# Transposed per-row mask sums in `edge_masks`: column-tiled PE accumulation, a bf16 split of the four quarter sums, and a second matmul that adds them up

A Trainium2 kernel in raw Bass, reviewed for correctness before it was run.

## The reference

~~~python
import numpy as np
import jax
import jax.numpy as jnp
def _softmax(x, axis=-1):
    return jax.nn.softmax(x, axis=axis)
def _gelu(x):
    return jax.nn.gelu(x, approximate=True)
def _silu(x):
    return jax.nn.silu(x)
def _sigmoid(x):
    return jax.nn.sigmoid(x)
def _layernorm(x, axis=-1, eps=1e-05):
    m = jnp.mean(x, axis=axis, keepdims=True)
    v = jnp.var(x, axis=axis, keepdims=True)
    return (x - m) / jnp.sqrt(v + eps)
def _scatter_add(tgt, idx, src, axis=0):
    return tgt.at[idx].add(src)
def _segment_sum(src, seg, n):
    return jax.ops.segment_sum(src, seg, n)
kernel_name = 'mk_gnn_preln_d2_gnn_r8_7bb3ac'
def setup_inputs(seed: int=0):
    np.random.seed(seed)
    _w = jnp.asarray
    def _rec_inputs():
        import jax
        import jax.numpy as jnp
        _gk = jax.random.key(seed)
        x = -0.000202 + 1 * jax.random.normal(jax.random.fold_in(_gk, 1), (6250, 64), jnp.float32)
        src = jax.random.randint(jax.random.fold_in(_gk, 2), (200000,), 0, 6250, jnp.int32)
        dst = jax.random.randint(jax.random.fold_in(_gk, 3), (200000,), 0, 6250, jnp.int32)
        _o = jnp.argsort(dst, stable=True)
        src = src[_o]
        dst = dst[_o]
        return (x, src, dst)
    x, src, dst = _rec_inputs()
    def _L0_gnn_setup():
        import jax, jax.numpy as jnp
        import numpy as np
        key = jax.random.key(seed)
        k1, k2, k3 = jax.random.split(key, 3)
        N, E, D = (12500, 156250, 64)
        feat = jax.random.normal(k1, (N, D), dtype=jnp.float32)
        src = jax.random.randint(k2, (E,), 0, N, dtype=jnp.int32)
        dst = jax.random.randint(k3, (E,), 0, N, dtype=jnp.int32)
        return {'feat': feat, 'src': src, 'dst': dst, 'n_nodes': N}
    _L0_gnn_all = _L0_gnn_setup()
    _L0_gnn_in = {k: v for k, v in _L0_gnn_all.items() if k in ()}
    del _L0_gnn_all
    def _L1_gnn_setup():
        import jax, jax.numpy as jnp
        import numpy as np
        N_NODES = 12500
        N_EDGES = 150000
        HID = 64
        N_LAYERS = 3
        GAMMA = -0.45
        ZETA = 1.05
        key = jax.random.key(seed)
        ks = jax.random.split(key, 8)
        s = 0.05
        return {'features': jax.random.normal(ks[0], (N_NODES, HID), jnp.float32), 'nb_W': jax.random.normal(ks[1], (N_LAYERS, HID, HID), jnp.float32) * s, 'nb_b': jnp.zeros((N_LAYERS, HID), jnp.float32), 'self_W': jax.random.normal(ks[2], (N_LAYERS, HID, HID), jnp.float32) * s, 'self_b': jnp.zeros((N_LAYERS, HID), jnp.float32), 'att1_W': jax.random.normal(ks[3], (N_LAYERS, 2 * HID, HID), jnp.float32) * s, 'att1_b': jnp.zeros((N_LAYERS, HID), jnp.float32), 'att2_W': jax.random.normal(ks[4], (N_LAYERS, HID, 1), jnp.float32) * s, 'att2_b': jnp.zeros((N_LAYERS, 1), jnp.float32), 'row': jax.random.randint(ks[5], (N_EDGES,), 0, N_NODES, jnp.int32), 'col': jax.random.randint(ks[6], (N_EDGES,), 0, N_NODES, jnp.int32)}
    _L1_gnn_all = _L1_gnn_setup()
    _L1_gnn_in = {k: v for k, v in _L1_gnn_all.items() if k in ('nb_W', 'nb_b', 'self_W', 'self_b', 'att1_W', 'att1_b', 'att2_W', 'att2_b')}
    del _L1_gnn_all
    return {'x': x, 'src': src, 'dst': dst, 'L1_gnn_nb_W': _L1_gnn_in['nb_W'], 'L1_gnn_nb_b': _L1_gnn_in['nb_b'], 'L1_gnn_self_W': _L1_gnn_in['self_W'], 'L1_gnn_self_b': _L1_gnn_in['self_b'], 'L1_gnn_att1_W': _L1_gnn_in['att1_W'], 'L1_gnn_att1_b': _L1_gnn_in['att1_b'], 'L1_gnn_att2_W': _L1_gnn_in['att2_W'], 'L1_gnn_att2_b': _L1_gnn_in['att2_b']}
def reference(x, src, dst, L1_gnn_nb_W, L1_gnn_nb_b, L1_gnn_self_W, L1_gnn_self_b, L1_gnn_att1_W, L1_gnn_att1_b, L1_gnn_att2_W, L1_gnn_att2_b):
    import jax
    import jax.numpy as jnp
    def _L0_gnn_ref(feat, src, dst, n_nodes):
        import jax, jax.numpy as jnp
        import numpy as np
        messages = feat[src]
        out = jax.ops.segment_sum(messages, dst, num_segments=n_nodes)
        return out
    def _L1_gnn_ref(features, nb_W, nb_b, self_W, self_b, att1_W, att1_b, att2_W, att2_b, row, col):
        import jax, jax.numpy as jnp
        import numpy as np
        N_NODES = 12500
        N_EDGES = 150000
        HID = 64
        N_LAYERS = 3
        GAMMA = -0.45
        ZETA = 1.05
        n = features.shape[0]
        x = features
        out = features
        for l in range(N_LAYERS):
            f1 = jax.nn.relu(x[row] @ nb_W[l] + nb_b[l])
            f2 = jax.nn.relu(x[col] @ self_W[l] + self_b[l])
            h = jax.nn.relu(jnp.concatenate([f1, f2], axis=1) @ att1_W[l] + att1_b[l])
            log_alpha = (h @ att2_W[l] + att2_b[l])[:, 0]
            mask = jnp.clip(jax.nn.sigmoid(log_alpha) * (ZETA - GAMMA) + GAMMA, 0.0, 1.0)
            rowsum = jax.ops.segment_sum(mask, row, num_segments=n) + 1e-06
            d_inv_sqrt = jnp.clip(rowsum ** (-0.5), 0.0, 10.0)
            vals = mask * d_inv_sqrt[row] * d_inv_sqrt[col]
            x = jax.ops.segment_sum(vals[:, None] * x[col], row, num_segments=n)
            out = out + x
        return out
    h = jnp.maximum(_layernorm(x, axis=-1), 0.0)
    x = x + _L0_gnn_ref(h, src, dst, 6250)
    h = jnp.maximum(_layernorm(x, axis=-1), 0.0)
    x = x + _L1_gnn_ref(h, L1_gnn_nb_W, L1_gnn_nb_b, L1_gnn_self_W, L1_gnn_self_b, L1_gnn_att1_W, L1_gnn_att1_b, L1_gnn_att2_W, L1_gnn_att2_b, src, dst)
    return x
_drawn_inputs = setup_inputs
def setup_inputs(seed=0):
    import zlib
    import numpy as np
    out = dict(_drawn_inputs(seed))
    spreads = {'L1_gnn_nb_b': (0.0, 0.8),
     'L1_gnn_self_b': (0.0, 0.8),
     'L1_gnn_att1_b': (0.0, 0.8),
     'L1_gnn_att2_b': (0.0, 0.8)}
    factors = {'L1_gnn_nb_W': 8.0, 'L1_gnn_self_W': 8.0, 'L1_gnn_att1_W': 8.0, 'L1_gnn_att2_W': 8.0}
    for name, (base, spread) in spreads.items():
        noise = np.random.default_rng([zlib.crc32(name.encode()), seed]).standard_normal(out[name].shape)
        drawn = base * np.exp(spread * noise) if base else spread * noise
        out[name] = jnp.asarray(drawn.astype(out[name].dtype))
    for name, factor in factors.items():
        out[name] = (out[name] * factor).astype(out[name].dtype)
    return out
~~~

## The kernel before

This version passed the check below.

Parts that the change does not touch are left out, as marked.

~~~python
import concourse.bass as bass
from concourse import mybir
from contextlib import ExitStack, contextmanager
F32 = mybir.dt.float32
BF16 = mybir.dt.bfloat16
FP8 = mybir.dt.float8e4
I32 = mybir.dt.int32
U8 = mybir.dt.uint8
ALU = mybir.AluOpType
ACT = mybir.ActivationFunctionType
X = mybir.AxisListType.X
P = 128
PARTS = 3
CH = 8
HOT = 56
COLS = 6
GROUPS = 6
WIN = COLS * GROUPS
BLOCK_KEY = 64
RANK0 = 8
GAMMA, ZETA = -0.45, 1.05
EPS_LN, EPS_SUM, D_MAX = 1e-5, 1e-6, 10.0
# ... lines 23 to 38 left out
def phase(nc, names, again=False):
    with ExitStack() as st:
        sems = {n: st.enter_context(nc.semaphore(n)) for n in names.split()}
# ... lines 42 to 78 left out
def allocate(nc, k, st):
    def sb(name, shape, dt):
        return st.enter_context(nc.sbuf_tensor(name, shape, dt))
# ... lines 82 to 107 left out
    k.spill_sems = {n: st.enter_context(nc.semaphore("spill_" + n)) for n in names.split()}
def allocate_sort(nc, k, st):
    def sb(name, shape, dt):
        return st.enter_context(nc.sbuf_tensor(name, shape, dt))
# ... lines 112 to 149 left out
def load_inputs(nc, k, src, dst, x):
# ... lines 151 to 155 left out
    with ExitStack() as st:
        def sb(name, shape, dt):
            return st.enter_context(nc.sbuf_tensor(name, shape, dt))
# ... lines 159 to 165 left out
        turn_ps = [[st.enter_context(nc.psum_tensor(f"end_ps{e}_{i}", [P, 4, P], F32)) for i in range(-(-tiles // 4))]
                   for e in range(2)]
        with phase(nc, "padded loaded rows_padded rows_loaded converted turned taken counted step") as (s, block):
# ... lines 169 to 200 left out
            def _(dve):
# ... lines 202 to 214 left out
                for e, ends in enumerate((k.srci, k.dsti)):
# ... lines 216 to 220 left out
                    move.then_inc(s["taken"], 1)
                    dve.wait_ge(s["taken"], e + 1)
                    step(nc.vector.tensor_single_scalar(blk[e][:, :], ends[:, :], 7, ALU.logical_shift_right))
                    inner = raw_f[e][:, :, :].rearrange("p j q -> p (j q)")[:, 0:k.NT].bitcast(I32)
# ... lines 225 to 235 left out
def sort_edges(nc, k):
    NB, NBP, HALF = k.NB, k.NBP, k.HALF
    with ExitStack() as st:
        def sb(name, shape, dt):
            return st.enter_context(nc.sbuf_tensor(name, shape, dt))
        def ps(name, shape, dt=F32):
            return st.enter_context(nc.psum_tensor(name, shape, dt))
# ... lines 243 to 263 left out
        with phase(nc, "passed keyed placed blocks_wide places_wide hot_ready twins_ready values_ready prefixed prefix_ready "
# ... lines 265 to 268 left out
            def _(pool):
                def fetch_key(c, b):
                    at = bass.ds(pool.value_load(k.starts[0:1, bass.ds(c, 1)]), WIN)
                    pool.tensor_tensor(local[:, b, :], k.key[:, at], k.bases[:, bass.ds(c, 1)].to_broadcast([P, WIN]),
                                       ALU.subtract).then_inc(s["keyed"], 1)
                def fetch_places(c, b):
                    at = bass.ds(pool.value_load(k.starts[0:1, bass.ds(c, 1)]), WIN)
                    pool.tensor_copy(place_w[:, b, :, :], k.place1[:, :, at]).then_inc(s["placed"], 1)
                def note_spills(c, b, step):
                    wait_count(pool, s, s["ranks_wide"], c + 3)
# ... lines 279 to 304 left out
            def _(pe):
# ... lines 306 to 308 left out
                def count_sooner(c, b):
                    pe.wait_ge(s["hot_ready"], c + 3)
                    pe.wait_ge(s["prefix_ready"], c + 1)
                    hold_waits(pe, s)
                    for a in range(COLS):
                        nc.tensor.matmul(sooner_ps[b][:, :, :], k.later[:, :], hot[:, b, a, :, :],
# ... lines 315 to 321 left out
                def add_ranks(c, b):
                    pe.wait_ge(s["folded"], c + 3)
                    pe.wait_ge(s["twins_ready"], c + 3)
                    pe.wait_ge(s["ranks_wide"], c + 1)
                    hold_waits(pe, s)
                    for n in range(NBP // 2):
                        nc.tensor.matmul(rank_ps[b][:, :], k.identb[:, :], folded[:, :, n], start=n == 0, stop=False,
# ... lines 329 to 334 left out
                def scatter(c, b):
                    pe.wait_ge(s["values_ready"], c + 3)
                    pe.wait_ge(s["spread"], c + 3)
                    pe.wait_ge(s["bins_ready"], c + 1)
                    hold_waits(pe, s)
                    for w in range(WIN):
                        last = nc.tensor.matmul(bins_ps[b][:, :], value[:, b, w, :], spread[:, w, :],
# ... lines 342 to 352 left out
            def _(act):
                for name in ("blocks_wide", "places_wide", "prefix_ready", "ranks_wide", "bins_ready"):
                    act.sem_inc(s[name], 2)
                def widen_blocks(c, b):
                    act.wait_ge(s["keyed"], c + 3)
                    act.wait_ge(s["hot_ready"], c + 2)
                    nc.scalar.activation(block_wide[:, :, :], local[:, b, :].unsqueeze(2).to_broadcast([P, WIN, NBP]),
                                         ACT.Copy).then_inc(s["blocks_wide"], 1)
                def widen_places(c, b):
                    act.wait_ge(s["placed"], c + 3)
                    act.wait_ge(s["values_ready"], c + 2)
                    nc.scalar.activation(place_wide[:, :, :], place_w[:, b, 0, :].unsqueeze(2).to_broadcast([P, WIN, NBP]),
                                         ACT.Copy).then_inc(s["places_wide"], 1)
                def take_prefix(c, b):
                    act.wait_ge(s["prefixed"], c + 3)
                    act.wait_ge(s["picked"], c + 1)
                    nc.scalar.activation(sooner[:, b, :, :], sooner_ps[b][:, :, :], ACT.Relu, bias=k.rank0[:, 0:1]).then_inc(s["prefix_ready"], 1)
                def take_bins(c, b, nth):
                    act.wait_ge(s["scattered"], c + 3)
                    act.wait_ge(stored[b], nth * 16)
                    nc.scalar.activation(bins[:, b, :], bins_ps[b][:, :], ACT.Copy).then_inc(s["bins_ready"], 1)
                def row(c, b, nth, first):
                    act.wait_ge(s["ranked"], c + 3)
# ... lines 376 to 378 left out
                    nc.scalar.activation(rank_wide[:, b, :, :], rank_ps[b][:, :].unsqueeze(2).to_broadcast([P, WIN, P]),
                                         ACT.Copy).then_inc(s["ranks_wide"], 1)
                    take_prefix(c + 1, 1 - b)
                    widen_blocks(c + 2, b)
# ... lines 383 to 404 left out
            def _(dve):
# ... lines 406 to 429 left out
                def pick_ranks(c, b):
# ... lines 431 to 437 left out
                    nc.vector.tensor_tensor(folded[:, :, :], picked_cols[:, :, 0:NBP // 2], picked_cols[:, :, NBP // 2:NBP],
                                            ALU.add).then_inc(s["folded"], 1)
                def spread_out(c, b):
                    dve.wait_ge(s["ranks_wide"], c + 3)
# ... lines 442 to 473 left out
def normalise(k, s, step, rows, h, centred):
# ... lines 475 to 482 left out
    step(dve.tensor_reduce(k.var[:, :], h, X, ALU.add))
    dve.tensor_scalar(k.var[:, :], k.var[:, :], 1.0 / k.D, EPS_LN, ALU.mult, ALU.add).then_inc(s["value_ready"], 1)
    inverse_root(s, step, k.var[:, :], k.root[:, :], k.inv[:, :], k.mean[:, :])
    step(dve.tensor_tensor(centred, centred, wide(k.inv), ALU.mult))
# ... lines 487 to 494 left out
def count_spills(nc, k):
    spans = [(a, min(a + 512, k.NT)) for a in range(0, k.NT, 512)]
    with ExitStack() as st:
        col_ps = [st.enter_context(nc.psum_tensor(f"col_ps{i}", [P, 512], F32)) for i in range(len(spans))]
        all_f = st.enter_context(nc.sbuf_tensor("all_f", [1, len(spans)], F32))
        with phase(nc, "summed step") as (s, block):
            @block.tensor
            def _(pe):
                for i, (a, z) in enumerate(spans):
                    last = nc.tensor.matmul(col_ps[i][:, 0:z - a], k.ones[:, :], k.spill[:, a:z], start=True, stop=True)
                last.then_inc(s["summed"], 1)
            @block.vector
            def _(dve):
                step = Chain(dve, s["step"])
                dve.wait_ge(s["summed"], 1)
                for i, (a, z) in enumerate(spans):
                    dve.tensor_copy(k.col_spills[:, a:z], col_ps[i][0:1, 0:z - a])
# ... lines 512 to 515 left out
def spilled_edges(nc, k, stored, gathers, by, acc, width, stage):
    NB, D = k.NB, k.D
# ... lines 518 to 534 left out
def spilled_column(nc, k, t, gathers, by, acc, width, stage, group, n):
    NB, D = k.NB, k.D
    with ExitStack() as st:
        def sb(name, shape, dt):
            return st.enter_context(nc.sbuf_tensor(name + "_" + stage, shape, dt))
# ... lines 540 to 547 left out
        total_ps = [st.enter_context(nc.psum_tensor(f"sp_ps{i}_{stage}", [P, group, width], F32)) for i in range(n)]
        with spill_phase(nc, k) as (s, block):
# ... lines 550 to 570 left out
            def _(dve):
# ... lines 572 to 584 left out
                if stage == "masks":
                    step(dve.tensor_tensor(row[:, 0, :], row[:, 0, :], row[:, 1, :], ALU.add))
                    step(dve.scalar_tensor_tensor(row[:, 0, :], row[:, 0, :], 0.0, k.w3[:, :], ALU.max, ALU.mult))
                    dve.tensor_reduce(logit[:, :], row[:, 0, :], X, ALU.add).then_inc(s["multiplied"], 1)
                    dve.wait_ge(s["multiplied"], 2)
                    step(dve.tensor_scalar(logit[:, :], logit[:, :], ZETA - GAMMA, GAMMA, ALU.mult, ALU.add))
# ... lines 591 to 600 left out
                dve.sem_inc(s["placed"], 1)
                dve.wait_ge(s["multiplied"], summed)
                for i in range(n):
                    part, share = acc[:, i * group:(i + 1) * group, :], total_ps[i][:, :, :]
# ... lines 605 to 610 left out
def build_and_sum(nc, k):
    NB, G, NG, D = k.NB, k.G, k.NG, k.D
    Q = NB * NG
    WORDS = P // 4
    with ExitStack() as st:
        def sb(name, shape, dt):
            return st.enter_context(nc.sbuf_tensor(name, shape, dt))
        def ps(name, shape, dt=F32):
            return st.enter_context(nc.psum_tensor(name, shape, dt))
# ... lines 620 to 627 left out
        with phase(nc, "passed hotT turned hot_ready counted counts_ready "
# ... lines 629 to 643 left out
            def _(sp):
                def row(r, b, nth, first):
                    for g in range(NG):
# ... lines 647 to 649 left out
                        sp.dma_start(k.hot_dram[bass.ds(r, 1), :, g, :, :].rearrange("r p a b -> (r p) a b"),
                                     hot[:, g, 0:3, :]).then_inc(stored[g], 16)
                each_row(sp, NB, row)
                for g in range(NG):
                    sp.wait_ge(stored[g], 16 * NB)
            @block.tensor
            def _(pe):
                def turn(r, g, b, first):
# ... lines 658 to 661 left out
                    elif g > 1:
                        pe.wait_ge(s["hot_ready"], g - 1)
                    hold_waits(pe, s)
                    for end in range(2):
                        for j in range(G):
# ... lines 667 to 670 left out
                def count(q, g, b, first=False):
                    if not (first and g == 0):
                        pe.wait_ge(s["counts_ready"], q)
                    pe.wait_ge(s["hot_ready"], q + 1)
                    hold_waits(pe, s)
                    for j in range(G):
                        last = nc.tensor.matmul(cnt_ps[:, j, :], hot[:, g, 2, j * P:(j + 1) * P].bitcast(FP8),
                                                hot[:, g, 3, j * P:(j + 1) * P].bitcast(FP8), start=True, stop=True)
                    last.then_inc(s["counted"], 1)
                def add_up(q, r, g, b):
                    pe.wait_ge(s["counts_ready"], q + 1)
                    pe.wait_ge(s["rows_ready"], r + 1)
                    pe.wait_ge(s["added"], q + 1)
                    for j in range(G):
                        for part in range(PARTS):
                            last = nc.tensor.matmul(sum_ps[:, j, :], counts[:, (b + g) % 2, j, :],
                                                    rows[:, b, part * D:(part + 1) * D],
                                                    start=part == 0, stop=part == PARTS - 1)
                    last.then_inc(s["summed"], 1)
                def row(r, b, nth, first):
                    for g in range(NG):
# ... lines 692 to 705 left out
            def _(act):
# ... lines 707 to 710 left out
                def row(r, b, nth, first):
                    for g in range(NG):
# ... lines 713 to 716 left out
                        nc.scalar.activation(hot[:, g, 2:4, :].rearrange("p a e -> p (a e)").bitcast(I32),
                                             word_ps[(b + g) % 2][:, :, :, :].rearrange("p a j w -> p (a j w)"),
                                             ACT.Copy).then_inc(s["hot_ready"], 1)
                        if g == 0:
                            nc.scalar.activation(rows[:, b, :].rearrange("p (a d) -> p a d", d=D),
                                                 k.table_s[:, bass.ds(r, 1), :, :].rearrange("p r a d -> p (r a) d"),
                                                 ACT.Copy).then_inc(s["rows_ready"], 1)
                        if g >= 1:
                            take_counts(r * NG + g - 1, g - 1, b)
# ... lines 726 to 730 left out
            def _(dve):
# ... lines 732 to 734 left out
                def add_in(q, g):
                    dve.wait_ge(s["summed"], q + 1)
                    dve.tensor_tensor(sums[:, g * G:(g + 1) * G, :], sums[:, g * G:(g + 1) * G, :], sum_ps[:, :, :],
                                      ALU.add).then_inc(s["added"], 1)
                def row(r, b, nth, first):
                    for g in range(NG):
# ... lines 741 to 744 left out
                                          float(HOT), ALU.is_equal, ALU.mult).then_inc(s["hotT"], 1)
                        if g >= 3:
                            add_in(r * NG + g - 3, g - 3)
                        elif not first:
                            add_in(r * NG + g - 3, NG + g - 3)
                each_row(dve, NB, row)
                for back in (3, 2, 1):
                    add_in(Q - back, NG - back)
                dve.wait_ge(s["added"], Q + 1)
def second_table(nc, k):
    with phase(nc, "value_ready root_ready step") as (s, block):
        block.scalar(sqrt_on_act(nc, k, s))
        @block.vector
        def _(dve):
            step = Chain(dve, s["step"])
            step(dve.tensor_tensor(nodes(k, k.res), nodes(k, k.res), k.one, ALU.add))
            normalise(k, s, step, nodes(k, k.res), nodes(k, k.cur), k.one)
def allocate_layers(nc, k, st):
    def sb(name, shape, dt):
        return st.enter_context(nc.sbuf_tensor(name, shape, dt))
    k.w1 = sb("w1", [k.D, 2 * k.D], F32)
    k.b1 = sb("b1", [2 * k.D, 1], F32)
    k.w2 = sb("w2", [2 * k.D, 2 * k.D], F32)
    k.b2 = sb("b2", [P, 2 * k.D], F32)
    k.w3 = sb("w3", [P, k.D], F32)
    k.b3 = sb("b3", [P, 1], F32)
    k.mask = sb("mask", [P, k.NB * k.NB], F32)
    k.sums = sb("sums", [P, k.NB], F32)
def node_products(nc, k, l, w):
    D, NB, BLK = k.D, k.NB, 4
    spans = [(a, min(a + BLK, NB)) for a in range(0, NB, BLK)]
    n = len(spans)
    with ExitStack() as st:
        def sb(name, shape, dt):
            return st.enter_context(nc.sbuf_tensor(name, shape, dt))
        def ps(name, shape, dt=F32):
            return st.enter_context(nc.psum_tensor(name, shape, dt))
        curT = sb("curT", [D, 2, BLK * P], F32)
        hid = sb("hid", [2 * D, 2, BLK * P], F32)
        rest = sb("rest", [P, 4, BLK, 2 * D], F32)
        turn_ps = [ps(f"turn_ps{i}", [D, BLK * P]) for i in range(2)]
        hid_ps = [ps(f"hid_ps{i}", [2 * D, BLK * P]) for i in range(2)]
        att_ps = [ps(f"att_ps{i}", [P, BLK, 2 * D]) for i in range(2)]
        with phase(nc, "cleared weights turned curT_ready hidden hid_ready attended taken first_ready rest_ready second_ready third_ready res_added", again=True) as (s, block):
            @block.sync
            def _(sp):
                def col(a):
                    return a[bass.ds(l, 1), :].rearrange("o d -> d o")
                at = bass.ds(l, 1)
                loads = [
                    (k.w1[:, 0:D], w.nb_w[at, :, :].rearrange("o a b -> (o a) b")),
                    (k.w1[:, D:2 * D], w.self_w[at, :, :].rearrange("o a b -> (o a) b")),
                    (k.b1[0:D, :], col(w.nb_b)), (k.b1[D:2 * D, :], col(w.self_b)),
                    (k.b2[:, D:2 * D], w.att1_b[at, :].rearrange("o d -> (o d)").partition_broadcast(P)),
                    (k.w3[:, :], w.att2_w[at, :, :].rearrange("o d x -> (o d x)").partition_broadcast(P)),
# ... lines 800 to 809 left out
            def _(pe):
# ... lines 811 to 819 left out
                def hide(m):
# ... lines 821 to 824 left out
                    nc.tensor.matmul(hid_ps[m % 2][:, 0:(z - a) * P], k.w1[:, :], curT[:, m % 2, 0:(z - a) * P],
                                     start=True, stop=True).then_inc(s["hidden"], 1)
                def attend(m):
                    a, z = spans[m]
                    pe.wait_ge(s["hid_ready"], m + 1)
                    if m >= 2:
                        pe.wait_ge(s["taken"], m - 1)
                    for j in range(z - a):
                        last = nc.tensor.matmul(att_ps[m % 2][:, j, :], hid[:, m % 2, j * P:(j + 1) * P], k.w2[:, :],
# ... lines 834 to 844 left out
            def _(act):
# ... lines 846 to 853 left out
                for m in range(n + 1):
                    if m < n:
# ... lines 856 to 859 left out
                        nc.scalar.activation(curT[:, m % 2, 0:(z - a) * P], turn_ps[m % 2][:, 0:(z - a) * P],
                                             ACT.Copy).then_inc(s["curT_ready"], 1)
                    if m >= 1:
                        relu(m - 1)
            @block.gpsimd
            def _(pool):
                pool.tensor_tensor(k.res[:, :], k.res[:, :], k.cur[:, :], ALU.add).then_inc(s["res_added"], 1)
                for m, (a, z) in enumerate(spans):
                    pool.wait_ge(s["first_ready"], m + 1)
                    if m >= 4:
                        pool.wait_ge(s["third_ready"], m - 3)
                    pool.tensor_tensor(rest[:, m % 4, 0:z - a, :], k.both[:, a:z, :], k.table[:, a:z, 0, :],
                                       ALU.subtract).then_inc(s["rest_ready"], 1)
                pool.wait_ge(s["res_added"], 1)
            @block.vector
            def _(dve):
                dve.memset(k.b2[:, 0:D], 0.0)
                dve.memset(k.w2[:, :], 0.0).then_inc(s["cleared"], 1)
                dve.wait_ge(s["cleared"], 1)
                dve.wait_ge(s["weights"], 16 * 9)
                for m in range(n + 1):
                    if m < n:
                        a, z = spans[m]
                        dve.wait_ge(s["attended"], m + 1)
                        dve.tensor_tensor(k.both[:, a:z, :], att_ps[m % 2][:, 0:z - a, :],
                                          k.b2[:, :].unsqueeze(1).to_broadcast([P, z - a, 2 * D]), ALU.add)\
                            .then_inc(s["taken"], 1)
                    if m >= 1:
                        u, v = spans[m - 1]
                        left = rest[:, (m - 1) % 4, 0:v - u, :]
                        dve.wait_ge(s["rest_ready"], m)
                        dve.tensor_copy(k.table[:, u:v, 1, :], left).then_inc(s["second_ready"], 1)
                    if m < n:
                        dve.wait_ge(s["taken"], m + 1)
                        dve.tensor_copy(k.table[:, a:z, 0, :], k.both[:, a:z, :]).then_inc(s["first_ready"], 1)
                    if m >= 1:
                        dve.wait_ge(s["second_ready"], m)
                        dve.tensor_tensor(k.table[:, u:v, 2, :], left, k.table[:, u:v, 1, :], ALU.subtract)\
                            .then_inc(s["third_ready"], 1)
                dve.wait_ge(s["third_ready"], n)
def edge_masks(nc, k):
    NB, G, NG, D = k.NB, k.G, k.NG, k.D
    SUMS_AT = max(0, NG - 2)
    with ExitStack() as st:
        def sb(name, shape, dt):
            return st.enter_context(nc.sbuf_tensor(name, shape, dt))
        def ps(name, shape, dt=F32):
            return st.enter_context(nc.psum_tensor(name, shape, dt))
        hotT = sb("hotT_a", [P, 2, NG, 2, G * P], U8)
        hot = sb("hot_a", [P, 2, NG, G * P], U8)
        rows = sb("rows_a", [P, 2, PARTS * D], BF16)
        weighed = sb("weighed", [P, 2, G, D], F32)
        logit = sb("logit", [P, 2, NB], F32)
        gate = sb("gate", [P, 2, NB], F32)
        fresh = sb("fresh", [P, NB], F32)
        parts = sb("parts", [P, NB, PARTS], BF16)
        pre_ps = [ps(f"pre_ps{g}", [P, 8, D]) for g in range(NG)]
        total_ps = ps("total_ps", [P, 512])
        sems = " ".join([f"in{b}_{g}" for b in range(2) for g in range(NG)] + ["src_in0", "src_in1"])
        with phase(nc, "passed rows_ready gathered weigh logits gated parts_ready summed taken step pool_step "
                       + sems, again=True) as (s, block):
            loaded = [[s[f"in{b}_{g}"] for g in range(NG)] for b in range(2)]
            src_loaded = [s["src_in0"], s["src_in1"]]
            @block.sync
            def _(sp):
                def row(r, b, nth, first):
                    tiles = k.hot_dram[bass.ds(r, 1), :, :, :, :].rearrange("r p g a b -> (r p) g a b")
                    for g in range(NG):
                        if not first:
                            wait_count(sp, s, s["gathered"], (r - 1) * NG + g + 1)
                        sp.dma_start(hotT[:, b, g, :, :], tiles[:, g, 0:2, :]).then_inc(loaded[b][g], 16)
                    wait_count(sp, s, s["summed"], r + 1)
                    sp.dma_start(hot[:, b, :, :], tiles[:, :, 2, :]).then_inc(src_loaded[b], 16)
                each_row(sp, NB, row)
            @block.tensor
            def _(pe):
                pe.sem_inc(s["summed"], 2)
                pe.sem_inc(s["gathered"], NG)
                def gather(q, r, g, b, nth):
                    pe.wait_ge(loaded[b][g], nth * 16)
                    pe.wait_ge(s["weigh"], q + 1)
                    if g == 0:
                        pe.wait_ge(s["rows_ready"], r + 1)
                    hold_waits(pe, s)
                    for j in range(G):
                        d = (g * G + j)
                        for end in range(2):
                            for part in range(PARTS):
                                table = rows[:, b, part * D:(part + 1) * D] if end == 0 else k.table_d[:, d, part, :]
                                last = nc.tensor.matmul(pre_ps[g][:, j, :], hotT[:, b, g, end, j * P:(j + 1) * P].bitcast(FP8),
                                                        table, start=end + part == 0, stop=end == 1 and part == 2)
                    last.then_inc(s["gathered"], 1)
                def sum_masks(r, b, nth):
                    pe.wait_ge(src_loaded[b], nth * 16)
                    pe.wait_ge(s["parts_ready"], r + 1)
                    pe.wait_ge(s["taken"], r + 1)
                    hold_waits(pe, s)
                    for g in range(NG):
                        for j in range(G):
                            t = g * G + j
                            last = nc.tensor.matmul(total_ps[:, 0:PARTS], hot[:, b, g, j * P:(j + 1) * P].bitcast(FP8),
                                                    parts[:, t, :], start=t == 0, stop=t == NB - 1)
                    last.then_inc(s["summed"], 1)
                def row(r, b, nth, first):
                    for g in range(NG):
                        gather(r * NG + g, r, g, b, nth)
                        if g == SUMS_AT and not first:
                            sum_masks(r - 1, 1 - b, nth if b == 1 else nth - 1)
                each_row(pe, NB, row)
                sum_masks(NB - 1, 0, NB // 2 + 1)
            @block.scalar
            def _(act):
                def gates(r, b):
                    act.wait_ge(s["logits"], r * NG + NG)
                    nc.scalar.activation(gate[:, b, :], logit[:, b, :], ACT.Sigmoid, bias=k.b3[:, 0:1])\
                        .then_inc(s["gated"], 1)
                def row(r, b, nth, first):
                    if not first:
                        act.wait_ge(s["gathered"], r * NG)
                    nc.scalar.activation(rows[:, b, :].rearrange("p (a d) -> p a d", d=D),
                                         k.table_s[:, bass.ds(r, 1), :, :].rearrange("p r a d -> p (r a) d"),
                                         ACT.Copy).then_inc(s["rows_ready"], 1)
                    if not first:
                        gates(r - 1, 1 - b)
                each_row(act, NB, row)
                gates(NB - 1, 0)
            @block.gpsimd
            def _(pool):
                def row(r, b, nth, first):
                    pool.sem_clear(s["pool_step"])
                    step = Chain(pool, s["pool_step"])
                    wait_count(pool, s, s["gated"], r + 1)
                    step(pool.tensor_scalar(fresh[:, :], gate[:, b, :], ZETA - GAMMA, GAMMA, ALU.mult, ALU.add))
                    step(pool.tensor_scalar(fresh[:, :], fresh[:, :], 0.0, 1.0, ALU.max, ALU.min))
                    pool.tensor_copy(k.mask[:, bass.ds(r * NB, NB)], fresh[:, :])
                    step(pool.tensor_copy(parts[:, :, 0], fresh[:, :]))
                    step(pool.tensor_tensor(fresh[:, :], fresh[:, :], parts[:, :, 0], ALU.subtract))
                    step(pool.tensor_copy(parts[:, :, 1], fresh[:, :]))
                    step(pool.tensor_tensor(fresh[:, :], fresh[:, :], parts[:, :, 1], ALU.subtract))
                    step(pool.tensor_copy(parts[:, :, 2], fresh[:, :]))
                    pool.sem_inc(s["parts_ready"], 1)
                each_row(pool, NB, row)
            @block.vector
            def _(dve):
                dve.sem_inc(s["weigh"], NG)
                dve.sem_inc(s["taken"], 1)
                def reduce(q, g, b):
                    dve.wait_ge(s["weigh"], q + NG + 1)
                    dve.tensor_reduce(logit[:, b, g * G:(g + 1) * G], weighed[:, (b + g) % 2, :, :], X, ALU.add)\
                        .then_inc(s["logits"], 1)
                def take(r, b):
                    dve.wait_ge(s["summed"], r + 3)
                    dve.tensor_reduce(k.sums[:, bass.ds(r, 1)], total_ps[:, 0:PARTS], X, ALU.add).then_inc(s["taken"], 1)
                def row(r, b, nth, first):
                    for g in range(NG):
                        q = r * NG + g
                        if not (first and g < 2):
                            dve.wait_ge(s["logits"], q - 1)
                        dve.wait_ge(s["gathered"], q + NG + 1)
                        dve.scalar_tensor_tensor(weighed[:, (b + g) % 2, :, :], pre_ps[g][:, 0:G, :], 0.0,
                                                 k.w3[:, :].unsqueeze(1).to_broadcast([P, G, D]),
                                                 ALU.max, ALU.mult).then_inc(s["weigh"], 1)
                        if g >= 1:
                            reduce(q - 1, g - 1, b)
                        elif not first:
                            reduce(q - 1, NG - 1, 1 - b)
                    if not first:
                        take(r - 1, 1 - b)
                each_row(dve, NB, row)
                reduce(NB * NG - 1, NG - 1, 0)
                take(NB - 1, 0)
                dve.wait_ge(s["taken"], NB + 1)
def scale_rows(nc, k):
    with phase(nc, "value_ready root_ready step", again=True) as (s, block):
        block.scalar(sqrt_on_act(nc, k, s))
        @block.vector
        def _(dve):
            step = Chain(dve, s["step"])
            dve.tensor_scalar(k.var[:, :], k.sums[:, :], EPS_SUM, None, ALU.add).then_inc(s["value_ready"], 1)
            inverse_root(s, step, k.var[:, :], k.root[:, :], k.inv[:, :], k.mean[:, :])
            step(dve.tensor_scalar(k.inv[:, :], k.inv[:, :], 0.0, D_MAX, ALU.max, ALU.min))
            step(dve.tensor_tensor(k.one, nodes(k, k.cur),
                                   k.inv[:, :].unsqueeze(2).to_broadcast([P, k.NB, k.D]), ALU.mult))
            split3(k, step, k.table_d, k.one, k.two)
def sum_messages(nc, k):
    NB, G, NG, D = k.NB, k.G, k.NG, k.D
    Q = NB * NG
    LATE = min(5, NG - 1)
    LOW = min(4, G - 1)
    with ExitStack() as st:
        def sb(name, shape, dt):
            return st.enter_context(nc.sbuf_tensor(name, shape, dt))
        def ps(name, shape, dt=F32):
            return st.enter_context(nc.psum_tensor(name, shape, dt))
        hot = sb("hot_b", [P, 2, NG, 2, G * P], U8)
        message = sb("message", [P, NG, G, PARTS, D], F32)
        total = sb("total", [P, 2, D], F32)
        low_ps = [ps(f"low_ps{i}", [P, 8, D]) for i in range(3)]
        high_ps = [ps(f"high_ps{i}", [P, 8, D]) for i in range(3)]
# ... lines 1059 to 1061 left out
        with phase(nc, "passed gathered low_scaled high_scaled rest_ready third_ready added taken row_done "
# ... lines 1063 to 1080 left out
            def _(pe):
                pe.sem_inc(s["added"], NG)
                def gather(q, r, g, b, nth):
# ... lines 1084 to 1086 left out
                    pe.wait_ge(s["high_scaled"], q + 4 - back)
                    hold_waits(pe, s)
                    for j in range(G):
                        for part in range(PARTS):
                            rows = low_ps[(b * NG + g) % 3][:, j, :] if j < LOW else high_ps[(b * NG + g) % 3][:, j - LOW, :]
                            last = nc.tensor.matmul(rows, hot[:, b, g, 0, j * P:(j + 1) * P].bitcast(FP8),
                                                    k.table_d[:, g * G + j, part, :],
                                                    start=part == 0, stop=part == PARTS - 1)
                    last.then_inc(s["gathered"], 1)
                def add_up(q, r, g, b):
                    pe.wait_ge(s["third_ready"], q + 1)
                    if g == 0:
                        pe.wait_ge(s["taken"], r + 1)
                    hold_waits(pe, s)
                    for j in range(G):
                        t = g * G + j
# ... lines 1103 to 1113 left out
            def _(act):
                act.sem_inc(s["row_done"], 2)
                act.sem_inc(s["high_scaled"], 3)
                def finish(r, b):
                    act.wait_ge(s["taken"], r + 3)
                    nc.scalar.activation(k.cur[:, bass.ds(r * D, D)], total[:, b, :], ACT.Copy, scale=k.inv[:, bass.ds(r, 1)])\
                        .then_inc(s["row_done"], 1)
                def row(r, b, nth, first):
                    for g in range(NG):
                        q = r * NG + g
                        act.wait_ge(s["gathered"], q + 1)
                        if not first:
                            act.wait_ge(s["added"], q + 1)
# ... lines 1127 to 1136 left out
            def _(pool):
                def row(r, b, nth, first):
                    for g in range(NG):
# ... lines 1140 to 1142 left out
                        pool.tensor_tensor(message[:, g, :, 1, :], message[:, g, :, 0, :], top[:, g, :, 0, :, 1],
                                           ALU.subtract).then_inc(s["rest_ready"], 1)
                each_row(pool, NB, row)
            @block.vector
            def _(dve):
                dve.sem_inc(s["low_scaled"], 3)
                dve.sem_inc(s["taken"], 2)
                def third(q, r, g, b):
                    dve.wait_ge(s["rest_ready"], q + 1)
                    dve.tensor_tensor(message[:, g, :, 2, :], message[:, g, :, 1, :], top[:, g, :, 1, :, 1],
                                      ALU.subtract).then_inc(s["third_ready"], 1)
                def take(r, b):
                    dve.wait_ge(s["row_done"], r + 1)
                    dve.wait_ge(s["added"], (r + 1) * NG + NG)
                    dve.tensor_reduce(total[:, b, :], sum_ps[b][:, :].rearrange("p (c d) -> p d c", d=D), X, ALU.add)\
                        .then_inc(s["taken"], 1)
                def row(r, b, nth, first):
                    for g in range(NG):
                        q = r * NG + g
                        dve.wait_ge(s["gathered"], q + 1)
                        if not first:
                            dve.wait_ge(s["added"], q + 1)
# ... lines 1165 to 1174 left out
def store(nc, k, out):
    whole = k.N // P
    with phase(nc, "stored summed") as (s, block):
        @block.vector
        def _(dve):
            dve.tensor_tensor(k.res[:, :], k.res[:, :], k.cur[:, :], ALU.add).then_inc(s["summed"], 1)
        @block.sync
        def _(sp):
            sp.wait_ge(s["summed"], 1)
            sp.dma_start(out[0:whole * P, :].rearrange("(b p) d -> p b d", p=P),
                         nodes(k, k.res)[:, 0:whole, :]).then_inc(s["stored"], 16)
# ... lines 1186 to 1188 left out
def gnn(nc, x, src, dst, nb_w, nb_b, self_w, self_b, att1_w, att1_b, att2_w, att2_b, out, cap=P):
# ... lines 1190 to 1193 left out
    k.slots_dram = nc.dram_tensor("slots_scratch", [2 * k.HALF, k.NB, P], U8).ap()
    k.hot_dram = nc.dram_tensor("hot_scratch", [k.NB, P, k.NG, 3, k.G * P], U8).ap()
    k.rows_a_dram = nc.dram_tensor("rows_a_scratch", [k.NB * P, k.D], F32).ap()
    k.rows_b_dram = nc.dram_tensor("rows_b_scratch", [k.NB * P, k.D], F32).ap()
# ... lines 1198 to 1219 left out
_INS = ["x", "src", "dst", "L1_gnn_nb_W", "L1_gnn_nb_b", "L1_gnn_self_W", "L1_gnn_self_b",
        "L1_gnn_att1_W", "L1_gnn_att1_b", "L1_gnn_att2_W", "L1_gnn_att2_b"]
def kernel(**inputs):
# ... lines 1223 to 1228 left out
    for name in _INS:
        a = _np.ascontiguousarray(inputs[name])
        arrays[f"in_{name}"] = a
        args.append(nc.dram_tensor(f"in_{name}", a.shape, _mybir.dt.from_np(a.dtype), kind="ExternalInput").ap())
    shape = inputs["x"].shape
    args.append(nc.dram_tensor("out_0", shape, _mybir.dt.float32, kind="ExternalOutput").ap())
# ... lines 1235 to 1238 left out
~~~

## The change

The mask-sum matmuls used the one-hot tile as the stationary operand to produce only three columns each. Now `parts[:, t, :]` is stationary and the one-hot tile streams past it, with successive tiles spread over four 32-column strips of the array so that they can overlap. ScalarE copies the quarter sums out, in fp32 and as the first of three bf16 parts, and GpSimd computes the other two parts. A short matmul against a column of ones then adds the partitions up and returns the sums to node-per-partition layout, one row later than before, with a dummy round at the start that lands in a spare column of `sums_from`.

~~~diff
--- before.py
+++ after.py
@@ -768,9 +768,10 @@
     k.b2 = sb("b2", [P, 2 * k.D], F32)
     k.w3 = sb("w3", [P, k.D], F32)
     k.b3 = sb("b3", [P, 1], F32)
     k.mask = sb("mask", [P, k.NB * k.NB], F32)
-    k.sums = sb("sums", [P, k.NB], F32)
+    k.sums_from = sb("sums", [P, k.NB + 1], F32)
+    k.sums = k.sums_from[:, 1:k.NB + 1]
 def node_products(nc, k, l, w):
     D, NB, BLK = k.D, k.NB, 4
     spans = [(a, min(a + BLK, NB)) for a in range(0, NB, BLK)]
     n = len(spans)
@@ -898,9 +899,10 @@
                             .then_inc(s["third_ready"], 1)
                 dve.wait_ge(s["third_ready"], n)
 def edge_masks(nc, k):
     NB, G, NG, D = k.NB, k.G, k.NG, k.D
-    SUMS_AT = max(0, NG - 2)
+    SUMS_AT = max(0, NG - 3)
+    ADD_AT = min(1, SUMS_AT)
     with ExitStack() as st:
         def sb(name, shape, dt):
             return st.enter_context(nc.sbuf_tensor(name, shape, dt))
         def ps(name, shape, dt=F32):
@@ -913,11 +915,15 @@
         gate = sb("gate", [P, 2, NB], F32)
         fresh = sb("fresh", [P, NB], F32)
         parts = sb("parts", [P, NB, PARTS], BF16)
         pre_ps = [ps(f"pre_ps{g}", [P, 8, D]) for g in range(NG)]
+        quarters = sb("quarters", [P, P], F32)
+        quarter_parts = sb("quarter_parts", [P, PARTS, P], BF16)
+        unit = sb("unit", [P, 1], BF16)
         total_ps = ps("total_ps", [P, 512])
         sems = " ".join([f"in{b}_{g}" for b in range(2) for g in range(NG)] + ["src_in0", "src_in1"])
-        with phase(nc, "passed rows_ready gathered weigh logits gated parts_ready summed taken step pool_step "
+        with phase(nc, "passed rows_ready gathered weigh logits gated parts_ready quartered quarters_taken quarters_ready summed taken "
+                       "pool_step "
                        + sems, again=True) as (s, block):
             loaded = [[s[f"in{b}_{g}"] for g in range(NG)] for b in range(2)]
             src_loaded = [s["src_in0"], s["src_in1"]]
             @block.sync
@@ -927,14 +933,14 @@
                     for g in range(NG):
                         if not first:
                             wait_count(sp, s, s["gathered"], (r - 1) * NG + g + 1)
                         sp.dma_start(hotT[:, b, g, :, :], tiles[:, g, 0:2, :]).then_inc(loaded[b][g], 16)
-                    wait_count(sp, s, s["summed"], r + 1)
+                    wait_count(sp, s, s["quartered"], r + 1)
                     sp.dma_start(hot[:, b, :, :], tiles[:, :, 2, :]).then_inc(src_loaded[b], 16)
                 each_row(sp, NB, row)
             @block.tensor
             def _(pe):
-                pe.sem_inc(s["summed"], 2)
+                pe.sem_inc(s["quartered"], 2)
                 pe.sem_inc(s["gathered"], NG)
                 def gather(q, r, g, b, nth):
                     pe.wait_ge(loaded[b][g], nth * 16)
                     pe.wait_ge(s["weigh"], q + 1)
@@ -951,25 +957,43 @@
                     last.then_inc(s["gathered"], 1)
                 def sum_masks(r, b, nth):
                     pe.wait_ge(src_loaded[b], nth * 16)
                     pe.wait_ge(s["parts_ready"], r + 1)
-                    pe.wait_ge(s["taken"], r + 1)
                     hold_waits(pe, s)
                     for g in range(NG):
                         for j in range(G):
                             t = g * G + j
-                            last = nc.tensor.matmul(total_ps[:, 0:PARTS], hot[:, b, g, j * P:(j + 1) * P].bitcast(FP8),
-                                                    parts[:, t, :], start=t == 0, stop=t == NB - 1)
+                            at = 32 * (t % 4)
+                            last = nc.tensor.matmul(total_ps[at:at + PARTS, 0:P], parts[:, t, :],
+                                                    hot[:, b, g, j * P:(j + 1) * P].bitcast(FP8), start=t < 4,
+                                                    stop=t >= NB - 4, tile_position=(0, at), skip_group_check=True)
+                    last.then_inc(s["quartered"], 1)
+                def add_quarters(next_but_one):
+                    pe.wait_ge(s["quarters_ready"], next_but_one)
+                    pe.wait_ge(s["taken"], next_but_one)
+                    hold_waits(pe, s)
+                    for part in range(PARTS):
+                        last = nc.tensor.matmul(total_ps[:, P:P + 1], quarter_parts[:, part, :], unit[:, :],
+                                                start=part == 0, stop=part == PARTS - 1)
                     last.then_inc(s["summed"], 1)
                 def row(r, b, nth, first):
                     for g in range(NG):
                         gather(r * NG + g, r, g, b, nth)
+                        if g == ADD_AT and not first:
+                            add_quarters(r)
                         if g == SUMS_AT and not first:
                             sum_masks(r - 1, 1 - b, nth if b == 1 else nth - 1)
                 each_row(pe, NB, row)
+                add_quarters(NB)
                 sum_masks(NB - 1, 0, NB // 2 + 1)
+                add_quarters(NB + 1)
             @block.scalar
             def _(act):
+                def take_quarters(r):
+                    act.wait_ge(s["quartered"], r + 3)
+                    act.wait_ge(s["summed"], r + 1)
+                    nc.scalar.activation(quarter_parts[:, 0, :], total_ps[:, 0:P], ACT.Copy)
+                    nc.scalar.activation(quarters[:, :], total_ps[:, 0:P], ACT.Copy).then_inc(s["quarters_taken"], 1)
                 def gates(r, b):
                     act.wait_ge(s["logits"], r * NG + NG)
                     nc.scalar.activation(gate[:, b, :], logit[:, b, :], ACT.Sigmoid, bias=k.b3[:, 0:1])\
                         .then_inc(s["gated"], 1)
@@ -980,10 +1004,12 @@
                                          k.table_s[:, bass.ds(r, 1), :, :].rearrange("p r a d -> p (r a) d"),
                                          ACT.Copy).then_inc(s["rows_ready"], 1)
                     if not first:
                         gates(r - 1, 1 - b)
+                        take_quarters(r - 1)
                 each_row(act, NB, row)
                 gates(NB - 1, 0)
+                take_quarters(NB - 1)
             @block.gpsimd
             def _(pool):
                 def row(r, b, nth, first):
                     pool.sem_clear(s["pool_step"])
@@ -997,20 +1023,28 @@
                     step(pool.tensor_copy(parts[:, :, 1], fresh[:, :]))
                     step(pool.tensor_tensor(fresh[:, :], fresh[:, :], parts[:, :, 1], ALU.subtract))
                     step(pool.tensor_copy(parts[:, :, 2], fresh[:, :]))
                     pool.sem_inc(s["parts_ready"], 1)
+                    wait_count(pool, s, s["quarters_taken"], r + 1)
+                    step(pool.tensor_tensor(quarters[:, :], quarters[:, :], quarter_parts[:, 0, :], ALU.subtract))
+                    step(pool.tensor_copy(quarter_parts[:, 1, :], quarters[:, :]))
+                    step(pool.tensor_tensor(quarter_parts[:, 2, :], quarters[:, :], quarter_parts[:, 1, :], ALU.subtract))
+                    pool.sem_inc(s["quarters_ready"], 1)
                 each_row(pool, NB, row)
             @block.vector
             def _(dve):
                 dve.sem_inc(s["weigh"], NG)
-                dve.sem_inc(s["taken"], 1)
+                dve.memset(unit[:, :], 1.0)
+                dve.memset(quarter_parts[:, :, :], 0.0).then_inc(s["quarters_ready"], 1)
+                dve.memset(total_ps[:, 0:P], 0.0).then_inc(s["taken"], 1)
                 def reduce(q, g, b):
                     dve.wait_ge(s["weigh"], q + NG + 1)
                     dve.tensor_reduce(logit[:, b, g * G:(g + 1) * G], weighed[:, (b + g) % 2, :, :], X, ALU.add)\
                         .then_inc(s["logits"], 1)
-                def take(r, b):
-                    dve.wait_ge(s["summed"], r + 3)
-                    dve.tensor_reduce(k.sums[:, bass.ds(r, 1)], total_ps[:, 0:PARTS], X, ALU.add).then_inc(s["taken"], 1)
+                def take(next_but_one):
+                    dve.wait_ge(s["summed"], next_but_one)
+                    dve.tensor_copy(k.sums_from[:, bass.ds(next_but_one - 1, 1)], total_ps[:, P:P + 1])\
+                        .then_inc(s["taken"], 1)
                 def row(r, b, nth, first):
                     for g in range(NG):
                         q = r * NG + g
                         if not (first and g < 2):
@@ -1023,13 +1057,14 @@
                             reduce(q - 1, g - 1, b)
                         elif not first:
                             reduce(q - 1, NG - 1, 1 - b)
                     if not first:
-                        take(r - 1, 1 - b)
+                        take(r)
                 each_row(dve, NB, row)
                 reduce(NB * NG - 1, NG - 1, 0)
-                take(NB - 1, 0)
-                dve.wait_ge(s["taken"], NB + 1)
+                take(NB)
+                take(NB + 1)
+                dve.wait_ge(s["taken"], NB + 2)
 def scale_rows(nc, k):
     with phase(nc, "value_ready root_ready step", again=True) as (s, block):
         block.scalar(sqrt_on_act(nc, k, s))
         @block.vector
~~~

## The check

The check is the build for the chip, then a run in the instruction-level simulator with its race detector on. The run must end, and the outputs must be finite and agree with the reference within bounds. The ways it can end:

A. it passes
B. a data race: two accesses to the same memory (SBUF, PSUM or DRAM) that nothing orders, a PSUM bank conflict among them
C. a semaphore race: a wait that different increments can meet, or an increment or clear that is not ordered with a wait and can change what the wait sees
D. deadlock or hang: instructions wait on each other for ever, whether the build finds the cycle, the simulator stops, or the run times out
E. NaN or inf turns up in an output or on the way
F. wrong values: finite, but they differ from the reference by more than the check allows
G. a read of memory that was never written or still holds another tile's data, or an access out of bounds
H. the build refuses the kernel: no space, an operand or instruction that the hardware rules do not allow, or a check of the builder such as low-precision accumulation
I. the chip stops the program with an error

## The review, before the run

Sizes: N=6250 gives NB=49. `pre_ps` has one bank per group, which fits G=NG=7: seven banks plus `total_ps` fill all eight. So SUMS_AT=4 and ADD_AT=1, and `total_ps` is one bank shared by two results: columns 0:128 (quarters) and column 128 (sum).

**Counts**
- `quartered` starts at 2. The load of row r waits for r+1, meaning `sum_masks(r-2)`. ScalarE waits for r+3, meaning `sum_masks(r)`. Right.
- `quarters_ready` gets 1 from the memset, then one per Pool row. `add_quarters(m)` therefore reads row m-2, for m=1..50. Pool's first increment depends on `add_quarters(1)`, so only the memset can satisfy the first wait.
- `taken` ends at 1+50=51=NB+2. `take(m)` writes column m-1, so row 0 lands in `sums[0]` and the dummy in the spare column.
- No deadlock: Pool raises `parts_ready` before it waits for `quarters_taken`, and ScalarE issues `gates(r-1)` before `take_quarters(r-1)`. The tail chain also closes.

**Buffers**
- `quarter_parts` and `quarters` are rewritten only after `act.wait_ge(s["summed"], r + 1)`, so PE and Pool have finished with the previous row.
- `parts` is safe: Pool's next row waits for `quarters_taken`.
- `unit` and both cleared regions are covered by the first waits of `add_quarters(1)`. PE passes these before any `sum_masks`.

**Accumulation and numerics**
- `start=t < 4` opens one group in each quadrant. The Trainium skill's PSUM page says `first_mm` clears bits per bank and quadrant, so the four groups do not disturb each other.
- The last tiles, 45..48, cover all four quadrants. `add_quarters` never interleaves with an open `sum_masks` group.
- Partitions outside the twelve written rows keep the memset zero, so there is no NaN.
- Three bf16 parts keep about fp32 precision.
- The `tile_position` columns match the output start partitions. Mixed bf16/FP8 operands were already in use.

**The `total_ps` bank between engines**
- PE against ScalarE is ordered. `add_quarters(r+1)` waits for `quarters_ready`, which follows `take_quarters(r-1)`.
- PE against VectorE inside the loop is ordered. `take(r)` comes after the gather of g=6, hence after `sum_masks(r-1)` at g=4. The next PE write, `add_quarters(r+1)`, waits for `taken`.
- ScalarE against VectorE is not ordered. In row r, `take_quarters(r-1)` reads columns 0:128 once `quartered` reaches r+2 and `summed` reaches r. `take(r)` reads column 128 once `summed` reaches r and g=6 is gathered. Neither engine waits on the other: `rows_ready(r)` is raised before ScalarE's reads, and `take_quarters(r-1)` needs only `taken` at r, meaning `take(r-1)`. Both reads cover all four quadrants of the same bank. The same PSUM page counts a ScalarE read with a VectorE read at disjoint columns as a collision.
- The tail is also open, with PE writing. After `add_quarters(NB)`, PE runs `sum_masks(NB - 1, ...)`, which no longer has `pe.wait_ge(s["taken"], r + 1)`. Its `parts_ready` wait traces back through `gated` and `logits` to the final `reduce`. VectorE issues `take(NB)` after that `reduce`, so nothing orders this read of column 128 against PE's writes to columns 0:128.

In likely timing these pairs are microseconds apart: ScalarE reads right after g=4, VectorE after g=6. A detector that needs overlap in time, or compares only bytes, would stay silent. A detector that requires an order between engines per bank will report it. The older phases shown give each bank a single reading engine (`low_ps` and `high_ps` are separate tensors), so the earlier pass says nothing about sharing.

Least trusted: the sharing of `total_ps` between `take_quarters` and `take`, together with the dropped `taken` wait in `sum_masks`.

Chances: A 29%, B 54%, C 3%, D 2%, E 2%, F 4%, G 1%, H 4%, I 1%.

Forecast: B

## The result

The version failed with a data race.

~~~text
PsumBankConflict: PSUM bank conflict (core 0): DVE READ(total_ps) and the earlier Activation READ(total_ps) both use PSUM bank 7, partitions 0-31, and nothing orders them: the earlier instruction is Activation instruction #1066 and engine DVE is only synchronized with Activation instructions through #1064. Two engines may not access one 2048-byte PSUM bank within the same 32-partition quadrant at the same time, reads included and whether or not their bytes overlap (here partitions 0-127 on Activation and 0-127 on DVE): the bank is one single-ported RAM per partition and the hardware does not arbitrate. On trn2 the NEFF runs to completion and NRT reports TRAINIUM_NC_ERROR_TYPE_PSUM_COLLISION (NRT_EXEC_COMPLETED_WITH_ERR, code 1004), a colliding read can return corrupted data and a colliding Activation or DVE write is mostly dropped; measured for every pairing of a PE write, an Activation read or write and a DVE read or write in one block, clean across quadrants and across banks. Order the two with a semaphore wait, or put them on different banks. (neuron-cc's scheduler fences such pairs, in a pass concourse does not run; Tile serializes the accesses to each PSUM bank.)
Prior Instruction I-5157 : ACT Activation out=[dt.float32@quarters_set:[[128, 128], [1, 128]]] in=[dt.float32@total_ps_set:[[512, 128], [1, 128]], 0, 1, 0] func=ActivationFunctionType.Copy  update:S[quarters_taken]++1
Current Instruction I-5411 : DVE TensorCopy out=[dt.float32@sums_set:R[DVE_tmp_5414][[50, 128], [1, 1]]] in=[dt.float32@total_ps_set+128:[[512, 128], [1, 1]]]  update:S[taken]++1
~~~

## The repair

A later version passed the same check. Against the failing version:

~~~diff
--- before.py
+++ after.py
@@ -952,18 +952,19 @@
                         for end in range(2):
                             for part in range(PARTS):
                                 table = rows[:, b, part * D:(part + 1) * D] if end == 0 else k.table_d[:, d, part, :]
                                 last = nc.tensor.matmul(pre_ps[g][:, j, :], hotT[:, b, g, end, j * P:(j + 1) * P].bitcast(FP8),
                                                         table, start=end + part == 0, stop=end == 1 and part == 2)
                     last.then_inc(s["gathered"], 1)
                 def sum_masks(r, b, nth):
                     pe.wait_ge(src_loaded[b], nth * 16)
                     pe.wait_ge(s["parts_ready"], r + 1)
+                    pe.wait_ge(s["taken"], r + 2)
                     hold_waits(pe, s)
                     for g in range(NG):
                         for j in range(G):
                             t = g * G + j
                             at = 32 * (t % 4)
                             last = nc.tensor.matmul(total_ps[at:at + PARTS, 0:P], parts[:, t, :],
                                                     hot[:, b, g, j * P:(j + 1) * P].bitcast(FP8), start=t < 4,
                                                     stop=t >= NB - 4, tile_position=(0, at), skip_group_check=True)
                     last.then_inc(s["quartered"], 1)
@@ -1051,20 +1052,20 @@
                             dve.wait_ge(s["logits"], q - 1)
                         dve.wait_ge(s["gathered"], q + NG + 1)
                         dve.scalar_tensor_tensor(weighed[:, (b + g) % 2, :, :], pre_ps[g][:, 0:G, :], 0.0,
                                                  k.w3[:, :].unsqueeze(1).to_broadcast([P, G, D]),
                                                  ALU.max, ALU.mult).then_inc(s["weigh"], 1)
                         if g >= 1:
                             reduce(q - 1, g - 1, b)
                         elif not first:
                             reduce(q - 1, NG - 1, 1 - b)
-                    if not first:
-                        take(r)
+                        if g == ADD_AT + 1 and not first:
+                            take(r)
                 each_row(dve, NB, row)
                 reduce(NB * NG - 1, NG - 1, 0)
                 take(NB)
                 take(NB + 1)
                 dve.wait_ge(s["taken"], NB + 2)
 def scale_rows(nc, k):
     with phase(nc, "value_ready root_ready step", again=True) as (s, block):
         block.scalar(sqrt_on_act(nc, k, s))
         @block.vector
~~~

## Which parts matter

Each of these was run through the same check:

- only the part of the repair at lines 961 to 961 (from `hold_waits(pe, s)`) of the failing version: deadlocked ("DeadlockException: Deadlock detected! / simulate(): machine quiescent with 10 timeline(s) still parked — deadlock: /   core 0 I-3931: parked on SemWait { wait: SyncWait { sync_type: semaphore, id: 191, ant_name: Some("quartered"), wait_mode: sem_ge_reg, wait_value: None, wait_reg: Some("SP_tmp_3928") }, receive_overhead_ns: 0 }")
- only the part of the repair at lines 1060 to 1061 (from `if not first:`) of the failing version: failed with a data race ("PsumBankConflict: PSUM bank conflict (core 0): PE WRITE(total_ps) and the earlier DVE READ(total_ps) both use PSUM bank 7, partitions 0-31, and nothing orders them: the earlier instruction is DVE instruction #1397 and engine PE is only synchronized with DVE instructions through #1392. Two engines may not access one 2048-byte PSUM bank within the same 32-partition quadrant at the same time, reads included and whether or not their bytes overlap (here partitions 0-127 on DVE and 0-2 on PE): the bank is one single-ported RAM per partition and the hardware do")

## Why

`total_ps` is one PSUM bank with two results in it. ScalarE reads columns 0:128 with `nc.scalar.activation(quarters[:, :], total_ps[:, 0:P], ACT.Copy)`. VectorE reads column 128 with `dve.tensor_copy(k.sums_from[:, bass.ds(next_but_one - 1, 1)], total_ps[:, P:P + 1])`. Both reads span partitions 0-127, so they share the bank in every quadrant.

**What orders the two reads.** In row r, `take_quarters(r - 1)` waits for `quartered` at r+2 and `summed` at r. `take(r)`, after the group loop, waits for `summed` at r. VectorE has also waited for the gathers of g=5 and g=6, which PE issues after `sum_masks(r - 1)` at g=4. That matmul group waits for `parts_ready`, which follows `gates(r - 1)`.

So VectorE is known to run after `gates(r - 1)`, but not after the two copies that ScalarE issues next. The message agrees: VectorE is synchronized through #1064 and the conflict is with #1066. In code order the gate activation is followed by the `quarter_parts` copy and then the `quarters` copy. The register-held destination fits a trip of the row loop; which row is not shown.

**The repair.** Two lines work together, and both are needed.

- `take(r)` moves to `g == ADD_AT + 1`, which is g=2 at this size.
- `sum_masks` gains `pe.wait_ge(s["taken"], r + 2)`. Called for row r-1, it waits for r+1. The memset gives 1 and `take(m)` brings the count to m+1, so this is exactly `take(r)`.

The order is now `take(r)`, `sum_masks(r - 1)`, `quartered`, `take_quarters(r - 1)`. In the other direction, `take_quarters(r - 2)` raises `quarters_taken`, Pool raises `quarters_ready`, `add_quarters(r)` raises `summed`, and only then does `take(r)` run. This is a semaphore order both ways, so it cures the fault and does not merely silence the check. No line of the repair is idle.

**The wait alone deadlocks.** In PE's code `sum_masks(r - 1)` stands at g=4, before the gathers of g=5 and g=6. In VectorE's code the unmoved `take(r)` stands after the waits for those gathers. At r=1, PE waits for `taken` to reach 2 while it is 1. `gathered` stands at 7+7+5=19, and VectorE at g=5 (q=12) waits for 20. PE waits for VectorE and VectorE waits for PE. The printed SP wait on `quartered` is a consequence: only a finished `sum_masks` raises it past its preset 2.

**The move alone races.** PE reaches `sum_masks(r - 1)` knowing only, through `parts_ready`, `gated` and `logits`, that VectorE's reduce at g=0 of row r is done. The message gives #1392 against #1397. After that reduce come a weigh and a reduce at g=1, a weigh and a reduce at g=2, then `take(r)`: five instructions. PE's write on partitions 0-2 is the first strip of `sum_masks`. ScalarE's later read would also be unordered with the early `take(r)`, but that run stopped at the PE pair.

**Not settled.** By the code, the tail of the failing version also left `sum_masks(NB - 1, ...)` unordered with `take(NB)`. No run reported that pair in the failing version, because the first conflict ended it. The new wait covers it: there it asks for NB+1, which is `take(NB)`. Giving the sum a bank of its own is no easy alternative, since `total_ps` is already bank 7. Another repair, not run, would be to make the unmoved `take(r)` in the row loop, but not the two calls of `take` in the tail, also wait for `quarters_taken` at r and to put a `taken` wait only before the final `sum_masks`.

## On a chip

It could do harm on a chip: the Trainium skill's page on PSUM reports a ScalarE read overlapping a VectorE read in one bank and quadrant as `PSUM_COLLISION`, status 1004, with mostly wrong data, disjoint columns included. Here that could damage the mask sums or the quarter sums if the two reads meet in time, and nothing shown settles how often they would.

## The review in hindsight

The review was right, and it named the reported pair. The deciding step was "Neither engine waits on the other: `rows_ready(r)` is raised before ScalarE's reads". It traced the paths between `take_quarters(r-1)` and `take(r)` in the same row and found that each depends on PE but not on the other. It did not stop at the disjoint columns, and checked the bank and the quadrants instead. Its step "ordered. `take(r)` comes after the gather of g=6" also holds; the deadlock of the lone wait fits VectorE waiting there for those late gathers.

The tail finding is sound by the code. The repair's wait closes it, though no run reported that pair in the failing version.

One weak point: "In likely timing these pairs are microseconds apart" rests on no figure shown. It appears to have fed the 29% for a pass, although the reads are unordered whatever their distance.

## What to carry to other kernels

When a second result is put into a PSUM bank that another engine reads, list every pair of engines on that bank, reads against reads included, and find a semaphore path for each pair in both directions. Disjoint columns give no protection, and two readers that both wait on the same producer are not thereby ordered with each other. Before adding a wait to close such a gap, check that the signal it needs is not issued, in the other engine's code order, behind a wait for work that the waiter issues after the new wait; otherwise the race turns into a deadlock.
